# A change to a kernel

A Trainium2 kernel in raw Bass. Each change is traced through the code before it is run; then its result is given, and at the end why.

## The inputs

From the reference program:

~~~python
kernel_name = 'mk_gnn_preln_d2_gnn_r8_310ea3'
~~~

The reference program's inputs, by name, type and shape:

~~~text
x: float32 [6250, 64]
src: int32 [206250]
dst: int32 [206250]
L0_gnn_W1: float32 [64, 128]
L0_gnn_b1: float32 [128]
L0_gnn_W2: float32 [128, 128]
L0_gnn_b2: float32 [128]
L0_gnn_W3: float32 [128, 128]
L0_gnn_b3: float32 [128]
L0_gnn_W4: float32 [128, 64]
L0_gnn_b4: float32 [64]
L1_gnn_WM1: float32 [64, 128]
L1_gnn_bM1: float32 [128]
L1_gnn_WM2: float32 [128, 128]
L1_gnn_bM2: float32 [128]
L1_gnn_WM3: float32 [128, 64]
L1_gnn_bM3: float32 [64]
L1_gnn_WU1: float32 [128, 128]
L1_gnn_bU1: float32 [128]
L1_gnn_WU2: float32 [128, 128]
L1_gnn_bU2: float32 [128]
L1_gnn_WU3: float32 [128, 64]
L1_gnn_bU3: float32 [64]
~~~

## The kernel

This version passes the check below. Parts that the changes do not touch are left out, as marked.

~~~python
import numpy as np
import concourse.bass as bass
from concourse import mybir
from contextlib import ExitStack, contextmanager
FP32 = mybir.dt.float32
BF16 = mybir.dt.bfloat16
I32 = mybir.dt.int32
I16 = mybir.dt.int16
FP32R = mybir.dt.float32r
FP16 = mybir.dt.float16
U16 = mybir.dt.uint16
U8 = mybir.dt.uint8
FP8 = mybir.dt.float8e4
ALU = mybir.AluOpType
ACT = mybir.ActivationFunctionType
AX = mybir.AxisListType
P = 128
N = 6250
E = 206250
F = 64
H = 128
NW = -(-N // P)
NCH = -(-E // P)
EP = (NCH + 1) * P
NPIV = -(-NCH // P)
FAR = 64 * P
RUN = 64
NU = -(-NW // 2)
NA = NW + NW % 2
FX = F + 1
FT = F + 2
FXP = 3 * FT + 2
TAG = 8192
SMALLEST = 2.0 ** -9
FP16_OF_BF16_ONE = 1.875
GROUP = 32
GROUPS = P // GROUP
HOT_RING = 5
CNT_RING = 3
SHORT = 3
TURNS = [(0, 3), (3, 5), (5, 7)]
LAST_TURNS = [(0, 2), (2, 3), (3, 4)]
KEY_RING = 4
A_RING = 2
BYTE_RING = 2
STEP = 4
SPANS = [(0, 2)] + [(w, min(w + STEP, NW)) for w in range(2, NW, STEP)]
PIECE = 7
PIECES = NW // PIECE
BLOCK_AT = [*range(0, NW - 4, 4), NW - 2, NW]
BLOCKS = len(BLOCK_AT) - 1
FIRST_PAIR = [lo // 2 for lo, hi in SPANS]
assert 4 * 512 <= NW * (P - FX) and NW <= 49 and 2 * P * NU < FAR and NW % PIECE == 0 and NW % 4 == 1 and NW % 2
class Phase:
    def __init__(self, nc, tag, sems):
        self.nc, self.tag, self.ctx, self.sems = nc, tag, ExitStack(), sems
    def sb(self, name, shape, dt=FP32):
        return self.ctx.enter_context(self.nc.sbuf_tensor(f"{self.tag}_{name}", shape, dt))
    def ps(self, name, shape, dt=FP32):
        return self.ctx.enter_context(self.nc.psum_tensor(f"{self.tag}_{name}", shape, dt))
    def sem(self, name):
        return self.sems.enter_context(self.nc.semaphore(f"{self.tag}_{name}"))
    def __enter__(self):
        return self
    def __exit__(self, *error):
        return self.ctx.__exit__(*error)
def group_of(u):
    return max(g for g, first in enumerate(FIRST_PAIR) if first <= u)
def steps(u):
    return 8 if u == 0 else 4 if u == NU - 1 else 7
def base(u):
    return sum(steps(v) for v in range(u))
def nodes_of(u, k):
    if u == 0:
        return range(16 * k, 16 * k + 16)
    if u == NU - 1:
        return range(20 * k, min(20 * k + 20, P // 2))
    return range(20 * k - 12 * (k > SHORT), 20 * k + 20 - 12 * (k >= SHORT))
def counted_with(s):
# ... lines 80 to 88 stand in the diff
        h64 = sums[:, :, 0:F]
        xin = xres[:, :, :]
        parts_pad = sb("parts_pad", [P, NW, FXP], BF16)
        parts66 = parts_pad[:, :, 0:3 * FT].rearrange("p w (t f) -> p w t f", f=FT)
        parts64 = parts66[:, :, :, 1:F + 1]
        ramp = sb("ramp", [P, P])
        part = sb("part", [P, 1])
        node128 = sb("node128", [P, NW])
        cut = sb("cut", [P, 1])
        node = sb("node", [P, NW])
        node_half = sb("node_half", [P, NW])
        grid_lo = sb("grid_lo", [P, P], BF16)
        grid_a = sb("grid_a", [P, NA], BF16)
        ones = sb("ones", [P, P])
        tri = sb("tri", [P, P])
        ident_b = sb("ident_b", [P, P], BF16)
        minus_b = sb("minus_b", [P, P], BF16)
        small_b = sb("small_b", [P, P], BF16)
        piv = sb("piv", [P, NPIV], I16)
        piv_bits = sb("piv_bits", [P, 2, NPIV], I16)
        piv_key = sb("piv_key", [P, 2, NPIV])
        piv_lo = sb("piv_lo", [P, NPIV, P], BF16)
        piv_hi = sb("piv_hi", [P, NPIV, NW], BF16)
        hist = sb("hist", [P, NW])
        hist_sum = sb("hist_sum", [P, NW])
        ones_w = sb("ones_w", [P, NW])
        row_f = sb("row_f", [P, NW])
        row128 = sb("row128", [P, NW])
        row_i = sb("row_i", [P, NW], I32)
        rows = sb("rows", [P, NW, P], I16)
        below = piv_lo[:, 0:STEP, :]
        below_n = sb("below_n", [P, NW])
        start_i = sb("start_i", [P, NW], I32)
        tag_parts = sb("tag_parts", [P, 2, NW])
        key_bytes = sb("key_bytes", [P, BYTE_RING, 4, 2 * RUN], BF16)
        keys_t = sb("keys_t", [P, KEY_RING, 2, P, 2], BF16)
        pairs = [sb(f"cnts{i}", [P, 2, NW, P // 2], U16) for i in range(A_RING)]
        cnts = [t[:, :, :, :].bitcast(FP8) for t in pairs]
        stats = sb("stats", [P, 5, NW])
        eps = sb("eps", [P, 1])
        hot_lo = [sb(f"hot_lo{i}", [P, GROUP, P], BF16) for i in range(HOT_RING)]
        hot_a = [sb(f"hot_a{i}", [P, P, NA], FP16) for i in range(2)]
        tmp = pairs[A_RING - 1][:, :, :, :].rearrange("p t w f -> p (t w f)").bitcast(FP32).rearrange("p (w f) -> p w f", f=F)
        ps_cnt = [ph.ps(f"ps_cnt{i}", [P, 2, 512]) for i in range(CNT_RING)]
        ps_out = [ph.ps(f"ps_out{i}", [P, 2, 256]) for i in range(2)]
        ps_key = [bank[:, 0, 512 - 2 * P:512].rearrange("p (k n) -> p k n", k=2) for bank in ps_cnt]
        first_keys = [ps_key[2], ps_key[0], ps_cnt[0][:, 1, 512 - 2 * P:512].rearrange("p (k n) -> p k n", k=2)]
        ps_hist, ps_row = ps_out[1][:, 0, 0:NW], ps_out[1][:, 0, 64:64 + NW]
        consts = ph.sem("constants_ready")
        tags = ph.sem("tag_columns")
        links = ph.sem("vector_steps")
        piv_in = ph.sem("pivots_loaded")
        x_in = ph.sem("x_loaded")
        piv_hot = ph.sem("pivot_one_hots")
        hist_out = ph.sem("histogram_out")
        hist_ready = ph.sem("histogram_ready")
        ranked = ph.sem("pivots_ranked")
        rows_known = ph.sem("rows_known")
        rows_in = [ph.sem(f"rows_in{i}") for i in range(2)]
        compared = ph.sem("rows_compared")
        halves_ready = ph.sem("halves_ready")
        starts_known = ph.sem("starts_known")
        edges_in = [ph.sem(f"edges_in{g}") for g in range(len(SPANS))]
        keyed = ph.sem("keyed")
        keys_copied = ph.sem("keys_copied")
        hot_ready = ph.sem("hot_ready")
        first_turned = ph.sem("first_keys_turned")
        counted = ph.sem("counted")
        copied = ph.sem("counts_copied")
        summed_out = ph.sem("window_summed")
        totalled = ph.sem("totalled")
        stored = [ph.sem(f"stored{i}") for i in range(A_RING)]
        summed, averaged, centred, squared, squares_summed, rooted, inverted, normalized = (
            ph.sem("norm_" + n) for n in ("summed", "averaged", "centred", "squared", "squares_summed", "rooted",
                                          "inverted", "normalized"))
        part0, rest, part1, rest2, part2 = (ph.sem(n) for n in ("part0", "rest", "part1", "rest2", "part2"))
        shares = [slice(NW * i // 4, NW * (i + 1) // 4) for i in range(4)]
        def wide(row, w):
            return stats[:, row, w, None].broadcast_to([P, w.stop - w.start, F])
        def both(u):
            return min(2, NW - 2 * u)
        sevenths = [slice(q * PIECE, (q + 1) * PIECE) for q in range(PIECES)]
        def left_over(q):
            return ps_out[q % 2][:, :, :].rearrange("p t f -> p (t f)")[:, 0:PIECE * F].rearrange("p (w f) -> p w f", f=F)
        with nc.Block() as block:
            @block.sync
            def _(sp):
# ... lines 176 to 178 left out
                for u in range(NU):
                    sp.wait_ge(copied, base(u + 1))
                    for i in range(PIECES):
                        sp.dma_start(dram["counts"][i, :, 2 * u:2 * u + both(u), :],
                                     pairs[u % A_RING][:, 0:both(u), i * PIECE:(i + 1) * PIECE, :].bitcast(U8).rearrange("p w c d -> p w (c d)")
                                     ).then_inc(stored[u % A_RING], 16)
                for i in range(A_RING):
                    sp.wait_ge(stored[i], 16 * PIECES * len(range(i, NU, A_RING)))
# ... lines 187 to 199 left out
                nc.gpsimd.iota(tag_parts[:, 1, :], [[P, NW]], TAG, 0, **kw).then_inc(tags, 1)
                nc.gpsimd.memset(parts66[:, :, 2, 0:FT:F + 1], 0.0).then_inc(tags, 1)
                def gather_rows(g, lo, hi):
                    for w in range(lo, hi):
                        nc.gpsimd.indirect_dma_start(rows[:, w, :], None, a["dst_rows"],
                                                     bass.IndirectOffsetOnAxis(ap=row_i[:, w:w + 1], axis=0)
                                                     ).then_inc(rows_in[g % 2], 16)
                def gather_edges(g, lo, hi):
                    pool.wait_ge(starts_known, g + 1)
                    for w in range(lo, hi):
                        nc.gpsimd.indirect_dma_start(edges[:, w, :, :].rearrange("p e k -> p (e k)"), None, a["edges"],
                                                     bass.IndirectOffsetOnAxis(ap=start_i[:, w:w + 1], axis=0)
                                                     ).then_inc(edges_in[g], 16)
                pool.wait_ge(rows_known, 1)
                gather_rows(0, *SPANS[0])
                gather_rows(1, SPANS[1][0], SPANS[1][1] - 1)
                gather_edges(0, *SPANS[0])
                gather_rows(1, SPANS[1][1] - 1, SPANS[1][1])
                gather_rows(2, *SPANS[2])
                gather_edges(1, *SPANS[1])
                gather_rows(3, *SPANS[3])
                pool.wait_ge(tags, 3)
                for t in range(2):
                    nc.gpsimd.tensor_scalar(parts66[:, :, t, 0:FT:F + 1], tag_parts[:, t, :, None].broadcast_to([P, NW, 2]), 1 / SMALLEST,
                                            None, ALU.mult).then_inc(tags, 1)
                for g in range(2, len(SPANS)):
                    gather_edges(g, *SPANS[g])
                    if g + 2 < len(SPANS):
                        gather_rows(g + 2, *SPANS[g + 2])
            @block.vector
            def _(dve):
                v = nc.vector
                done = [0]
                def link(ins):
                    done[0] += 1
                    ins.then_inc(links, 1)
                    dve.wait_ge(links, done[0])
                def find_pivots():
                    dve.wait_ge(consts, 3)
                    v.tensor_scalar(tri[:, :], ramp[:, :], part[:, 0:1], None, ALU.is_gt)
                    v.tensor_scalar(ident_b[:, :], ramp[:, :], part[:, 0:1], None, ALU.is_equal)
                    v.tensor_scalar(minus_b[:, :], ramp[:, :], part[:, 0:1], -1.0, ALU.is_equal, ALU.mult)
                    v.tensor_scalar(small_b[:, :], ramp[:, :], part[:, 0:1], SMALLEST, ALU.is_equal, ALU.mult)
                    dve.wait_ge(piv_in, 16)
                    v.tensor_scalar(piv_bits[:, 0, :], piv[:, :], 127, None, ALU.bitwise_and)
                    link(v.tensor_scalar(piv_bits[:, 1, :], piv[:, :], 7, None, ALU.logical_shift_right))
                    link(v.tensor_copy(piv_key[:, :, :], piv_bits[:, :, :]))
                    v.tensor_tensor(piv_lo[:, :, :], ramp[:, None, :].broadcast_to([P, NPIV, P]),
                                    piv_key[:, 0, :, None].broadcast_to([P, NPIV, P]), ALU.is_equal)
                    v.tensor_tensor(piv_hi[:, :, :], ramp[:, None, 0:NW].broadcast_to([P, NPIV, NW]),
                                    piv_key[:, 1, :, None].broadcast_to([P, NPIV, NW]), ALU.is_equal).then_inc(piv_hot, 1)
                def sum_pivots():
                    dve.wait_ge(hist_out, 1)
                    link(v.tensor_copy(hist[:, :], ps_hist))
                    dve.wait_ge(consts, 9)
                    v.tensor_scalar(node_half[:, :], node[:, :], -0.5, None, ALU.add).then_inc(halves_ready, 1)
                    link(v.tensor_tensor_scan(hist_sum[:, :], ones_w[:, :], hist[:, :], 0.0, ALU.mult, ALU.add))
                    v.tensor_tensor(hist_sum[:, :], hist_sum[:, :], hist[:, :], ALU.subtract).then_inc(hist_ready, 1)
                def find_rows():
                    dve.wait_ge(ranked, 1)
                    link(v.tensor_scalar(row_f[:, :], ps_row, -1.0, 0.0, ALU.add, ALU.max))
                    v.tensor_scalar(row128[:, :], row_f[:, :], float(P), float(P // 2), ALU.mult, ALU.add)
                    v.tensor_copy(row_i[:, :], row_f[:, :]).then_inc(rows_known, 1)
                def find_starts(g):
                    lo, hi = SPANS[g]
                    dve.wait_ge(compared, hi)
                    v.scalar_tensor_tensor(start_i[:, lo:hi], below_n[:, lo:hi], 0.5, row128[:, lo:hi], ALU.mult, ALU.add).then_inc(starts_known, 1)
                def match(hot, grid, k, width, u, c, n):
                    shape = [P, n, width // 2, 2]
                    return v.tensor_tensor(hot.rearrange("p c (k t) -> p c k t", t=2),
                                           grid[:, :].rearrange("p (k t) -> p k t", t=2)[:, None, :, :].broadcast_to(shape),
                                           keys_t[:, u % KEY_RING, k, c:c + n, None, :].broadcast_to(shape), ALU.is_equal)
                def chunk_hots(u, c, n):
                    if c == 0:
                        dve.wait_ge(keys_copied, u + 1)
                        if u >= 2:
                            dve.wait_ge(counted, base(u - 1))
                    match(hot_a[u % 2][:, c:c + n, :], grid_a, 1, NA, u, c, n)
                def lane_hots(u, q):
                    s = u * GROUPS + q
# ... lines 280 to 290 stand in the diff
                def norm_mean(q):
                    dve.wait_ge(summed, q + 1)
                    v.tensor_scalar(stats[:, 1, shares[q]], stats[:, 0, shares[q]], 1.0 / F, None, ALU.mult).then_inc(averaged, 1)
                def norm_centre(q):
                    dve.wait_ge(averaged, q + 1)
                    v.tensor_tensor(h64[:, shares[q], :], xin[:, shares[q], :], wide(1, shares[q]),
                                    ALU.subtract).then_inc(centred, 1)
                def norm_squares(q):
                    dve.wait_ge(squared, q + 1)
                    v.tensor_reduce(stats[:, 2, shares[q]], tmp[:, shares[q], :], AX.X, ALU.add).then_inc(squares_summed, 1)
                def norm_invert():
                    dve.wait_ge(rooted, 1)
                    link(v.reciprocal(stats[:, 4, :], stats[:, 3, :]))
                def norm_scale(q):
                    v.scalar_tensor_tensor(h64[:, sevenths[q], :], h64[:, sevenths[q], :], 0.0, wide(4, sevenths[q]), ALU.max,
                                           ALU.mult).then_inc(normalized, 1)
                v.memset(eps[:, :], 1e-5 * SMALLEST ** 2)
                find_pivots()
                sum_pivots()
                find_rows()
                dve.wait_ge(x_in, 16)
                for q in range(4):
                    norm_total(q)
                for q in range(4):
                    norm_mean(q)
                for q in range(4):
                    norm_centre(q)
                    if q == 1:
                        find_starts(0)
                for q in range(4):
                    norm_squares(q)
                chunk_hots(0, 0, GROUP)
                lane_hots(0, 0)
                find_starts(1)
                norm_invert()
                for q in range(PIECES):
                    norm_scale(q)
                chunk_hots(0, GROUP, GROUP)
                lane_hots(0, 1)
                chunk_hots(0, 2 * GROUP, GROUP)
                lane_hots(0, 2)
                find_starts(2)
                chunk_hots(0, 3 * GROUP, GROUP)
                lane_hots(0, 3)
                for u in range(1, NU):
                    last = u == NU - 1
                    if u > 1:
                        chunk_hots(u, 0, P // 2 if last else P)
                    for q in range(GROUPS // 2 if last else GROUPS):
# ... lines 340 to 353 stand in the diff
            def _(act):
                def take_bytes(u):
                    g = group_of(u)
                    to = key_bytes[:, u % BYTE_RING, :, :].rearrange("p k (w e) -> p k w e", e=RUN)
                    source = edges[:, 2 * u:2 * u + both(u), :, :].bitcast(U8).broadcast_to([P, 2, RUN, 4])
                    act.wait_ge(edges_in[g], 16 * (SPANS[g][1] - SPANS[g][0]))
                    nc.scalar.activation(to[:, 0, :, :], source[:, :, :, 0], ACT.Identity, scale=1 / 64)
                    nc.scalar.activation(to[:, 1, :, :], source[:, :, :, 1], ACT.Identity, scale=-4.0)
                    nc.scalar.activation(to[:, 2, :, :], source[:, :, :, 0], ACT.Sign, bias=cut[:, 0:1])
                def take_distances(u):
                    to = key_bytes[:, u % BYTE_RING, 3, :].rearrange("p (w e) -> p w e", e=RUN)
                    for t in range(2):
                        w = min(2 * u + t, NW - 1)
                        last = nc.scalar.activation(to[:, t, :], edges[:, w, :, 1], ACT.Identity, bias=node128[:, w:w + 1],
                                                    scale=float(-P))
                    last.then_inc(keyed, 1)
                def copy_keys(u, b):
                    act.wait_ge(counted, b + 1)
                    if u >= KEY_RING:
                        act.wait_ge(hot_ready, GROUPS * (u - KEY_RING + 1))
                    if u < NU - 1:
                        nc.scalar.activation(keys_t[:, u % KEY_RING, :, :, :], ps_key[b % CNT_RING][:, :, :, None].broadcast_to([P, 2, P, 2]),
                                             ACT.Identity, scale=64.0).then_inc(keys_copied, 1)
                        return
                    for t in range(2):
                        e = slice(t * RUN, (t + 1) * RUN)
                        last = nc.scalar.activation(keys_t[e, u % KEY_RING, :, 0:P // 2, :],
                                                    ps_key[b % CNT_RING][e, :, t * P // 2:(t + 1) * P // 2, None].broadcast_to([RUN, 2, P // 2, 2]),
                                                    ACT.Identity, scale=64.0)
                    last.then_inc(keys_copied, 1)
                def copy_counts(u, k):
                    b = base(u) + k
                    if k == 0 and u >= A_RING:
                        act.wait_ge(stored[u % A_RING], 16 * PIECES * (u // A_RING))
                        act.wait_ge(summed_out, 2 * (u - A_RING) + 2)
                    if k == 0 and u == A_RING - 1:
                        act.wait_ge(squares_summed, 4)
                    act.wait_ge(counted, b + 1)
                    d = nodes_of(u, k)
                    to = pairs[u % A_RING][:, :, :, :]
                    if u == NU - 1:
                        to = to[:, 0, :, :].rearrange("p a (t n) -> p t a n", t=2)
                    nc.scalar.activation(to[:, :, :, d.start // 2:d.stop // 2],
                                         ps_cnt[b % CNT_RING][:, :, 0:len(d) // 2 * NW].rearrange("p t (n a) -> p t a n", a=NW),
                                         ACT.Copy, bias=0.01, scale=256 / FP16_OF_BF16_ONE).then_inc(copied, 1)
                def compare_rows(g, first=0, stop=2 * STEP):
                    lo, hi = SPANS[g]
                    act.wait_ge(rows_in[g % 2], 16 * sum(b - a for a, b in SPANS[g % 2:g + 1:2]))
                    if g:
                        act.wait_ge(compared, lo)
                    for w in range(lo + first, min(lo + stop, hi)):
                        nc.scalar.activation(below[:, w - lo, :], rows[:, w, :], ACT.Sign, bias=node_half[:, w:w + 1], scale=-1.0,
                                             accum_out=below_n[:, w:w + 1]).then_inc(compared, 1)
                def copy_first_keys(u):
                    act.wait_ge(first_turned, u + 1)
                    nc.scalar.activation(keys_t[:, u, :, :, :], first_keys[u][:, :, :, None].broadcast_to([P, 2, P, 2]),
                                         ACT.Identity, scale=64.0).then_inc(keys_copied, 1)
                def copy_first(lo, hi):
                    for k in range(lo, hi):
                        copy_counts(0, k)
                def round0(q):
                    act.wait_ge(normalized, q + 1)
                    nc.scalar.activation(parts64[:, sevenths[q], 0, 0:F], h64[:, sevenths[q], :], ACT.Identity).then_inc(part0, 1)
                def round1(q):
                    act.wait_ge(rest, q + 1)
                    nc.scalar.activation(parts64[:, sevenths[q], 1, 0:F], left_over(q), ACT.Identity).then_inc(part1, 1)
                def round2(q):
                    act.wait_ge(rest2, q + 1)
                    nc.scalar.activation(parts64[:, sevenths[q], 2, 0:F], left_over(q), ACT.Identity).then_inc(part2, 1)
                act.wait_ge(halves_ready, 1)
                nc.scalar.activation(key_bytes[:, 0, 0, 0:1], node_half[:, 0:1], ACT.Sign)
                compare_rows(0)
                for q, w in enumerate(shares):
                    act.wait_ge(centred, q + 1)
                    nc.scalar.activation(tmp[:, w, :], h64[:, w, :], ACT.Square).then_inc(squared, 1)
                act.wait_ge(consts, 9)
                take_bytes(0)
                take_distances(0)
                copy_first_keys(0)
                compare_rows(1)
# ... lines 434 to 439 left out
                round1(0)
                round0(3)
                round1(1)
                round2(0)
                compare_rows(2)
                round2(1)
                round0(4)
                take_bytes(1)
                take_distances(1)
                copy_first(2, 4)
                copy_first_keys(1)
                round1(2)
                round0(5)
                round1(3)
                round2(2)
                round2(3)
                copy_first(4, 6)
                take_bytes(2)
                take_distances(2)
                round0(6)
                round1(4)
                copy_first_keys(2)
                round1(5)
                round2(4)
                compare_rows(3)
                round2(5)
                round1(6)
                round2(6)
                copy_first(6, steps(0))
                for u in range(1, NU):
                    for k in range(steps(u)):
                        if k == SHORT and 0 < u < NU - 2:
                            copy_keys(u + 2, base(u) + k)
                        copy_counts(u, k)
                        if 0 < u < NU - 2 and k == 0:
                            take_bytes(u + 2)
                        if 0 < u < NU - 2 and k == 1:
                            take_distances(u + 2)
                        for g in range(4, len(SPANS)):
                            pair, at = compare_step(g)
                            if u == pair and 0 <= k - at < -(-(SPANS[g][1] - SPANS[g][0]) // 2):
                                compare_rows(g, 2 * (k - at), 2 * (k - at) + 2)
            @block.tensor
            def _(pe):
                def turn_keys(u, to):
                    pe.wait_ge(keyed, u + 1)
                    low, tile, top, away = (key_bytes[:, u % BYTE_RING, i, :] for i in range(4))
                    nc.tensor.matmul(to, top, minus_b[:, None, :].broadcast_to([P, 2, P]), start=True, stop=False)
                    nc.tensor.matmul(to[:, 0, :], low, ident_b[:, :], start=False, stop=False)
                    nc.tensor.matmul(to[:, 1, :], tile, ident_b[:, :], start=False, stop=False)
                    return nc.tensor.matmul(to[:, 1, :], away, ident_b[:, :], start=False, stop=True)
                def count(u, k):
                    b = base(u) + k
                    d = nodes_of(u, k)
                    if b >= CNT_RING:
                        pe.wait_ge(copied, b - CNT_RING + 1)
                    if b in (2, 6):
                        pe.wait_ge(keys_copied, 1 if b == 2 else 3)
                    if k == SHORT and 0 < u < NU - 2:
                        turn_keys(u + 2, ps_key[b % CNT_RING])
                    for odd in range(2):
                        kind = (BF16, FP16)[odd]
                        for j, c in enumerate(d[odd::2]):
                            s = u * GROUPS + c // GROUP
                            if c % GROUP == 0:
                                pe.wait_ge(hot_ready, s + 1)
                            for t in range(2):
                                e = slice(t * RUN, (t + 1) * RUN)
                                last = nc.tensor.matmul(ps_cnt[b % CNT_RING][:, t, j * NW:(j + 1) * NW],
                                                        hot_lo[s % HOT_RING][e, c % GROUP, :].bitcast(kind),
                                                        hot_a[u % 2][e, c, 0:NW].bitcast(kind),
                                                        start=(c == d[0]), stop=(c == d[-1]))
                    last.then_inc(counted, 1)
                def use(u, lo, hi):
                    for t in range(lo, hi):
                        w, c = 2 * u + t // (NW + 1), t % (NW + 1)
                        to = ps_out[u % 2][:, w % 2, 0:3 * FX].rearrange("p (t f) -> p t f", f=FX)
                        with_check = slice(w % 2, w % 2 + FX)
                        if t == 0:
                            pe.wait_ge(copied, base(u + 1))
# ... lines 520 to 526 stand in the diff
                            last = nc.tensor.matmul(to, cnts[u % A_RING][:, w % 2, c, :],
                                                    parts66[:, c, :, with_check], start=(c == 0), stop=False)
                        else:
                            last = nc.tensor.matmul(to, small_b[:, :], parts66[:, w, :, with_check],
                                                    start=False, stop=True)
                        if c == NW:
                            last.then_inc(summed_out, 1)
                pe.wait_ge(piv_hot, 1)
                for j in range(NPIV):
                    last = nc.tensor.matmul(ps_hist, piv_lo[:, j, :], piv_hi[:, j, :], start=(j == 0), stop=(j == NPIV - 1))
                last.then_inc(hist_out, 1)
                pe.wait_ge(hist_ready, 1)
                nc.tensor.matmul(ps_row, tri[:, :], hist[:, :], start=True, stop=False)
                nc.tensor.matmul(ps_row, ones[:, :], hist_sum[:, :], start=False, stop=True).then_inc(ranked, 1)
                pe.wait_ge(consts, 9)
                turn_keys(0, first_keys[0]).then_inc(first_turned, 1)
                def take_first(q):
                    pe.wait_ge(part0, q + 1)
                    if q >= 2:
                        pe.wait_ge(part2, q - 1)
                    nc.tensor.matmul(left_over(q), ident[:, :], h64[:, sevenths[q], :], start=True, stop=False)
                    nc.tensor.matmul(left_over(q), minus_b[:, :], parts64[:, sevenths[q], 0, 0:F], start=False, stop=True).then_inc(rest, 1)
                def take_second(q):
                    pe.wait_ge(part1, q + 1)
                    nc.tensor.matmul(left_over(q), minus_b[:, :], parts64[:, sevenths[q], 1, 0:F], start=False, stop=True,
                                     skip_group_check=True).then_inc(rest2, 1)
                def count_first(lo, hi):
                    for k in range(lo, hi):
                        count(0, k)
                count_first(0, 2)
                take_first(0)
                take_first(1)
                take_second(0)
                take_second(1)
                take_first(2)
                take_first(3)
                count_first(2, 4)
                pe.wait_ge(copied, 4)
                turn_keys(1, first_keys[1]).then_inc(first_turned, 1)
                take_second(2)
                take_second(3)
                count_first(4, 6)
                take_first(4)
                take_first(5)
                turn_keys(2, first_keys[2]).then_inc(first_turned, 1)
                take_second(4)
                take_second(5)
                take_first(6)
                take_second(6)
                count_first(6, steps(0))
                for u in range(1, NU):
                    for i, (lo, hi) in enumerate(TURNS if u < NU - 1 else LAST_TURNS):
                        third = 2 * (NW + 1) * i // len(TURNS), 2 * (NW + 1) * (i + 1) // len(TURNS)
                        if u == 1:
                            use(0, *third)
                        for k in range(lo, hi):
                            count(u, k)
                        if u > 1:
                            use(u - 1, *third)
                use(NU - 1, 0, both(NU - 1) * (NW + 1))
def counts_of(pattern):
    table, seen = [], {}
    for engine in pattern:
        seen[engine] = seen.get(engine, 0) + 1
        table.append((engine, seen[engine]))
    return table
RAW_RING = 4
WIDE_RING = 3
AHEAD = 2
EXPAND = counts_of(["pool"] * AHEAD + [("dve", "act")[(e % PIECES) % 2] for e in range(AHEAD, BLOCKS * PIECES)]
                   + [("dve", "act", "pool", "dve", "act", "pool", "dve")[e % PIECES] for e in range(BLOCKS * PIECES)])
LATER = BLOCKS * PIECES
ORDER = [(b, i) for b in range(BLOCKS) for i in range(PIECES)]
ORDER += [(b, i) for b in range(2) for i in range(PIECES - 1)] + [(b, PIECES - 1) for b in range(2)]
ORDER += [(b, i) for b in range(2, BLOCKS) for i in range(PIECES)]
LAST_PIECE = [LATER + ORDER[LATER:].index((b, PIECES - 1)) for b in range(BLOCKS)]
STEPS = ["m1", "m2", "m3", "ty", "w3", "w4", "tx", "th", "u3", "u2", "tu", "u1"]
def place(step, b):
    if step[0] == "u":
        return LAST_PIECE[b] + {"u1": 2, "u2": 4, "u3": 6}[step] + (b == 1)
# ... lines 607 to 626 left out
def net(nc, sems, dram, xres, sums, hT, edges, seen_sums, ident, W, Bc, left, out, hints, checked_all, general_path):
    general_sync, general_gpsimd, general_vector, general_scalar, general_tensor = general_path
    with Phase(nc, "net", sems) as ph:
        sb = ph.sb
        first = sb("first", [P, NW, 2 * H], FP32R)
        flat_sums = sums.rearrange("p w f -> p (w f)")
# ... lines 633 to 714 left out
        def features_of(w, rows):
            return flat_sums[:, w * FX + 1 - w % 2:w * FX + 1 - w % 2 + rows]
# ... lines 717 to 741 left out
        with nc.Block() as block:
# ... lines 743 to 809 left out
            def _(dve):
# ... lines 811 to 857 left out
                def centre(b):
# ... lines 859 to 862 left out
                    v.tensor_reduce(stats[:, 0, 0:n], by_turn(xres[:, w, :], b), AX.X, ALU.add).then_inc(n_sum, 1)
# ... lines 864 to 869 left out
                def sum_squares(b):
                    dve.wait_ge(n_square, b + 1)
                    v.tensor_reduce(stats[:, 2, 0:size(b)], flat(squares, b), AX.X, ALU.add).then_inc(n_sqsum, 1)
# ... lines 873 to 943 left out
                def compare():
# ... lines 945 to 949 left out
                    v.tensor_reduce(totals[:, 0:1], tally[:, 0, :], AX.X, ALU.add).then_inc(checks, 1)
# ... lines 951 to 953 left out
                    v.tensor_reduce(totals[:, 1:2], tally[:, 2, :], AX.X, ALU.add).then_inc(checked, 1)
# ... lines 955 to 1298 left out
def general(nc, sems, a, ident, W, Bc, left, out, hints, checked_all):
    with Phase(nc, "any", sems) as ph:
# ... lines 1301 to 1319 left out
        total = sb("total", [P, H])
# ... lines 1321 to 1323 left out
        ps_out = [ph.ps(f"ps_out{i}", [P, 3 * H]) for i in range(2)]
# ... lines 1325 to 1332 left out
        column_in, scattered, totalled, added = (
            [ph.sem(f"{n}{k}") for k in range(3)] for n in ("column_in", "scattered", "totalled", "added"))
# ... lines 1335 to 1337 left out
        sums = [(parts64, F, h64, True), (parts[:, :, :, :], H, feat[:, :, :], True), (parts64, F, z64, False)]
# ... lines 1339 to 1385 left out
        def general_vector(dve, flagged):
# ... lines 1387 to 1392 left out
            def normalize(k):
                wide = [P, NW, F]
                link(v.tensor_reduce(stats[:, 0, :], x[:, :, :], AX.X, ALU.add))
# ... lines 1396 to 1398 left out
                v.tensor_reduce(stats[:, 2, :], rest[:, :, 0:F], AX.X, ALU.add).then_inc(summed, 1)
# ... lines 1400 to 1408 left out
            def begin(k):
                p, width, acc, with_self = sums[k]
                for w in range(NW):
                    if with_self:
                        link(v.tensor_tensor(total[:, 0:width], p[:, w, 2, :], p[:, w, 1, :], ALU.add))
                        v.tensor_tensor(acc[:, w, :], total[:, 0:width], p[:, w, 0, :], ALU.add).then_inc(added[k], 1)
                    else:
                        link(v.memset(total[:, 0:width], 0.0))
                        v.tensor_copy(acc[:, w, :], total[:, 0:width]).then_inc(added[k], 1)
                    dve.wait_ge(added[k], w + 1)
            def add_columns(k):
                p, width, acc, with_self = sums[k]
                with dve.Fori(0, NCH) as i:
# ... lines 1422 to 1430 left out
                    for w in range(NW):
                        dve.wait_ge(scattered[k], i * NW + (w + 1))
                        v.tensor_reduce(total[:, 0:width],
                                        ps_out[w % 2][:, 0:3 * width].rearrange("p (t f) -> p f t", f=width), AX.X,
                                        ALU.add).then_inc(totalled[k], 1)
                        dve.wait_ge(totalled[k], i * NW + (w + 1))
                        v.tensor_tensor(acc[:, w, :], acc[:, w, :], total[:, 0:width], ALU.add).then_inc(added[k], 1)
# ... lines 1438 to 1474 left out
        def general_scalar(act, flagged, before):
# ... lines 1476 to 1478 left out
            def take(k):
                width = sums[k][1]
# ... lines 1481 to 1501 left out
        def general_tensor(pe, flagged):
            def add_columns(k):
                p, width, acc, with_self = sums[k]
                with pe.Fori(0, NCH) as i:
# ... lines 1506 to 1511 left out
                    for w in range(NW):
                        pe.wait_ge(added[k], i * NW + (NW + max(w - 1, 0)))
                        nc.tensor.matmul(ps_out[w % 2][:, 0:3 * width], dst_hot[:, w, :], message[:, 0:3 * width],
# ... lines 1515 to 1543 left out
def gnn(nc, a, out):
    with ExitStack() as ctx:
# ... lines 1546 to 1553 left out
        sums = hT[:, NW * (P - FX):NW * P].rearrange("p (w f) -> p w f", f=FX)
# ... lines 1555 to 1606 left out
        build(nc, ctx, dram, a, xres, sums, edges, seen_sums, ident, load_rest)
        checked_all = ctx.enter_context(nc.semaphore("checked_all"))
        general_path = general(nc, ctx, a, ident, W, Bc, left, out, hints, checked_all)
        net(nc, ctx, dram, xres, sums, hT, edges, seen_sums, ident, W, Bc, left, out, hints, checked_all, general_path)
# ... lines 1611 to 1631 left out
~~~

## The check

Each version is built for the chip and then run in the instruction-level simulator with its race detector on. The run must end, and the outputs must be finite and agree with the reference within bounds. A version can fail by a data race, a semaphore race, a deadlock, NaN or inf, wrong values, a read of memory that it has not written, or a refusal by the build. The simulator fills memory that was never written with NaN and refuses most reads of bytes that still belong to an earlier tile.

## Change 1, to the kernel above

~~~diff
--- before.py
+++ after.py
@@ -80,9 +80,9 @@
     u, q = divmod(s, GROUPS)
     return base(u) + 1 + max(k for k in range(steps(u)) if nodes_of(u, k).start < GROUP * (q + 1))
 def compare_step(g):
-    return {4: (2, 1)}.get(g, (FIRST_PAIR[g] - 5, 1))
+    return {4: (2, 1), 5: (4, 1)}.get(g, (FIRST_PAIR[g] - 6, 1))
 def starts_at(g):
-    return {3: (1, 3)}.get(g, (FIRST_PAIR[g] - 4, 1))
+    return {3: (1, 3), 4: (3, 1), 5: (5, 1)}.get(g, (FIRST_PAIR[g] - 5, 1))
 def build(nc, sems, dram, a, xres, sums, edges, seen_sums, ident, load_rest):
     with Phase(nc, "build", sems) as ph:
         sb = ph.sb
@@ -280,11 +280,9 @@
                     if s >= HOT_RING:
                         dve.wait_ge(counted, counted_with(s - HOT_RING))
                     match(hot_lo[s % HOT_RING][:, :, :], grid_lo, 0, P, u, GROUP * q, GROUP).then_inc(hot_ready, 1)
-                def total_pair(u):
-                    n = both(u)
-                    dve.wait_ge(summed_out, 2 * u + n)
-                    v.tensor_reduce(sums[:, 2 * u:2 * u + n, :],
-                                    ps_out[u % 2][:, 0:n, 0:3 * FX].rearrange("p w (t f) -> p w f t", t=3), AX.X,
+                def total(w):
+                    dve.wait_ge(summed_out, 2 * (w // 2) + both(w // 2))
+                    v.tensor_reduce(sums[:, w, :], ps_out[w // 2 % 2][:, w % 2, 0:3 * FX].rearrange("p (t f) -> p f t", t=3), AX.X,
                                     ALU.add).then_inc(totalled, 1)
                 def norm_total(q):
                     v.tensor_reduce(stats[:, 0, shares[q]], xin[:, shares[q], :], AX.X, ALU.add).then_inc(summed, 1)
@@ -340,14 +338,16 @@
                         if u == 1:
                             chunk_hots(u, GROUP * q, GROUP)
                         lane_hots(u, q)
-                        if q == 0 and u >= 3:
-                            total_pair(u - 3)
+                        if q in (0, 2) and u >= 3:
+                            total(2 * (u - 3) + q // 2)
                         for g in range(3, len(SPANS)):
                             if (u, q) == starts_at(g):
                                 find_starts(g)
-                for u in range(NU - 3, NU):
-                    total_pair(u)
-                dve.wait_ge(totalled, NU)
+                    if last:
+                        total(2 * (u - 3) + 1)
+                for w in range(2 * (NU - 3), NW):
+                    total(w)
+                dve.wait_ge(totalled, NW)
                 v.tensor_copy(seen_sums[:, 0:NW:2, :], sums[:, 0:NW:2, 0:1])
                 link(v.tensor_copy(seen_sums[:, 1:NW:2, :], sums[:, 1:NW:2, F:FX]))
             @block.scalar
@@ -520,7 +520,7 @@
                             if u == 0:
                                 pe.wait_ge(tags, 5)
                             if u >= 2:
-                                pe.wait_ge(totalled, u - 1)
+                                pe.wait_ge(totalled, 2 * (u - 1))
                         if u == 0 and t < NW and c % PIECE == 0:
                             pe.wait_ge(part2, c // PIECE + 1)
                         if c < NW:
~~~

### Trace

1. The hunks in order.
 - `compare_step`: g=5 is pinned to (4, 1) and the later groups use `FIRST_PAIR[g] - 6`. This moves ACT's `compare_rows` and touches `rows`, `below`, `below_n`, `compared`, `rows_in`.
 - `starts_at`: g=4 and g=5 are pinned and the later groups use `FIRST_PAIR[g] - 5`. This moves DVE's `find_starts` and touches `start_i`, `starts_known`.
 - `total_pair(u)` becomes `total(w)`. It reduces one window from `ps_out[w // 2 % 2][:, w % 2, ...]` into `sums[:, w, :]`, with one `totalled` increment per window.
 - The DVE loop calls `total` at q=0 and q=2, calls one extra after the last pair, runs a tail over windows and waits for `totalled` at NW.
 - PE's `use` waits for `2 * (u - 1)` in place of `u - 1`.

2. Constants. NW=49 and NU=25. SPANS is (0,2), (2,6), (6,10) up to (46,49), 13 groups. FIRST_PAIR is 0,1,3,5,7,9,11,13,15,17,19,21,23.
 Old compares for g=4..12 sat at u=2,4,6,8,...,18; new ones sit at 2,4,5,7,9,11,13,15,17.
 Old starts for g=3..12 sat at 1,3,5,7,...,19; new ones sit at 1,3,5,6,8,10,12,14,16,18.
 g=4 and g=5 keep their places, and g from 6 onward moves one pair earlier. All places are distinct and ascending, and all lie in 1..NU-2, so `if u == pair` meets each one. Those pairs have 7 steps, so k=1 and k=2 exist. For g=12 of size 3, ceil(3/2)=2 trips give windows 46,47 and then 48.

3. Can an earlier compare wait for rows that have not been requested? Pool issues `gather_rows(g + 2, ...)` after `gather_edges(g)`, which waits `starts_known, g + 1`. So compare g needs find_starts(g-2).
 - g=6, at ACT (5,1), needs starts(4) at DVE (3,1).
 - g=7, at (7,1), needs starts(5) at (5,1).
 - g=8, at (9,1), needs starts(6) at (6,1).
 - g=12, at (17,1), needs starts(10) at (14,1).
 Each is at least two pairs earlier. The shared `rows_in[g % 2]` stays clean: group g+2 is requested only after starts(g), which waits `compared, hi`, and so after ACT consumed group g. No mixed increments can meet the wait.

4. Can DVE stall in `find_starts(g)`, moved to (U,1)? It waits `compared, hi`, supplied by ACT at (U-1, k=2).
 For g=6 that is DVE (6,1) against ACT (5,2), reached after `copy_counts(5,0..2)`. Those need PE counts 5,0..2, whose hot tiles DVE made during pair 5. ACT's `summed_out, 2 * (u - A_RING) + 2` for u=5 is 8, meaning use(3), run in PE iteration 4. The `stored` wait depends on SP, whose store loop waits only for copies.
 For g=4 at DVE (3,1), ACT (2,2) is needed, and its summed_out wait is 2, from use(0). No cycle through these.

5. The consumer deadline for edges. `take_bytes(u + 2)` first needs group g at u = FIRST_PAIR[g]-2. Starts now come at FIRST_PAIR[g]-5, so for g=6 at 6 against 9. `start_i`, `below_n`, `rows` and `edges` have a separate column per window, so moving earlier overwrites nothing live. `below` is an output scratch that only ACT writes here, guarded by `act.wait_ge(compared, lo)`.

6. Does every window get exactly one total? For u=3..23, q=0 and q=2 give windows 2(u-3) and 2(u-3)+1, that is 0..41. At u=24 only q=0,1 run, so q=0 gives 42, and the q=2 call is missing; `total(2 * (u - 3) + 1)` under `if last` supplies 43. The tail `range(2 * (NU - 3), NW)` is 44..48. That is 49 in ascending order, which meets `dve.wait_ge(totalled, NW)`.

7. The wait inside `total`. w=0 and w=1 wait for 2, w=43 waits for 44, and w=48 waits for 2*24+1=49. `use` increments once per window at `c == NW`, in order, and use(24) handles one window, so 49 is reached. Both windows of a pair wait for the whole pair, which matters because both live in one 2 KiB bank: [P,2,256] fp32. Could PE write that bank during either read? The bank's next writer is use(u+2).

8. PE's guard there. `pe.wait_ge(totalled, 2 * (u - 1))` in use(u) needs windows 0..2u-3, the last being the odd window of pair u-2. For u=2 it needs 2, windows 0 and 1; for u=24 it needs 46, windows 0..45. Increments come from DVE alone in program order, and they are attached to the reduces, so the count means both reads of the bank have completed. No PSUM conflict remains.

9. The odd total is now later, at q=2: does that close a cycle? In PE iteration U, the turn-0 counts k=0..2 cover nodes 0..59 and need lane hots q=0,1 only. Then use(U-1) waits for total(2(U-3)+1), which DVE issues after lane_hots(U,2). That lane tile has s=4U+2 and waits `counted_with(4U-3)`, pair U-1 q=1: the last k with start below 64 is k=3 (start 60), so base(U-1)+4, already counted in iteration U-1. The total itself waits for use(U-3), from iteration U-2. Example U=3: total(0) at q=0, starts(4) at q=1, total(1) at q=2; none needs use(2). DVE gets through.

10. The last iteration, U=24. PE counts k=0,1 over nodes 0..39, then use(23) waits for 44. DVE makes lane tiles 96 and 97; the latter needs `counted_with(92)` from pair 23. Then total(42) and total(43) wait for 44 from use(21). After that total(44) and total(45) wait for 46 from use(22), run in iteration 23, and release use(24). Totals 46 and 47 follow use(23), and 48 follows use(24). It ends.

11. Operand form. The input [P,195] viewed "p (t f) -> p f t" with t=3 is [P,65,3], and reducing the innermost axis leaves [P,65], matching `sums[:, w, :]`. It is one PSUM input on VectorE, which the Trainium skill's PSUM page permits. The three blocks are summed as before. `w // 2 % 2` parses as (w//2)%2, the same bank as `use` writes.

12. `sums` also holds `h64`. Could total(1) overwrite features still being read? PE's last reader is take_first(6), and ACT's is round0(6), which take_first waits on by `part0`. Both precede the use(0) increments that total waits for. The final copies to `seen_sums` come after the wait for 49. Later readers in lines left out cannot be judged, but the block's end state is unchanged.

13. Weighing. The semaphore rescaling agrees at producer, consumer and final wait, the short last pair is handled, and the earlier compare schedule keeps its sources ahead. The riskiest new access is the odd window's later read of `ps_out`, closed by `pe.wait_ge(totalled, 2 * (u - 1))`. The forecast is a pass.

Verdict before the run: it passes the check (chance of passing: 93 in 100).

### Result

The version passed the check. It also gave the right result on a Trainium2 chip.

## Why change 1 passed

A near version failed with a data race:

~~~text
PsumBankConflict: PSUM bank conflict (core 0): DVE READ(build_ps_out1) and the earlier PE WRITE(build_ps_out1) both use PSUM bank 7, partitions 0-31, and nothing orders them: the earlier instruction is PE instruction #1009 and engine DVE is only synchronized with PE instructions through #990.
Prior Instruction I-2945 :  PE Matmult out=[dt.float32@build_ps_out1_set+256:[[512, 128], [1, 195]]] in=[dt.bfloat16@build_parts_pad_set+6801:[[9800, 128], [66, 3], [1, 65]], dt.float8e4@build_cnts1_set+10624:[[12544, 128], [1, 128]]] start_tensor_calc=False stop_tensor_calc=False tile_size=(128, 128) tile_position=(0, 0) 
[cut]
~~~

From that version to this one:

~~~diff
--- before.py
+++ after.py
@@ -282,5 +282,5 @@
                     match(hot_lo[s % HOT_RING][:, :, :], grid_lo, 0, P, u, GROUP * q, GROUP).then_inc(hot_ready, 1)
                 def total(w):
-                    dve.wait_ge(summed_out, w + 1)
+                    dve.wait_ge(summed_out, 2 * (w // 2) + both(w // 2))
                     v.tensor_reduce(sums[:, w, :], ps_out[w // 2 % 2][:, w % 2, 0:3 * FX].rearrange("p (t f) -> p f t", t=3), AX.X,
                                     ALU.add).then_inc(totalled, 1)
~~~

The weak place is the split of `total_pair(u)` into `total(w)`. Both windows of a pair share one PSUM bank: `ps_out` is `[P, 2, 256]` fp32, 2 KiB per partition. PE writes the even half, then the odd. An even reduce released after its own window alone would read the bank while PE writes the other half.

The line that holds is `dve.wait_ge(summed_out, 2 * (w // 2) + both(w // 2))`: each reduce waits for the whole pair. The old `2 * u + n` gave the same protection.

The near version had `w + 1`, and its run raised `PsumBankConflict` on bank 7. The PE write is at `build_ps_out1_set+256`, the odd half. Its operand offsets, 6801 = 34*200 + 1 and 10624 = 6272 + 34*128, put it at c=34 of an odd window. DVE was synchronized only through #990, and the write is #1009. The printed part of the message does not name the DVE instruction, but only an even window's reduce fits: for an odd window, `w + 1` already counts the whole pair.

The deciding rule is the PSUM page's: two engines on one bank and quadrant collide even at disjoint columns. The message applies the same rule.

On the other side, `pe.wait_ge(totalled, 2 * (u - 1))` keeps `use(u)` out until both reduces of pair u-2 have finished. Both runs reported for this version, simulator and chip, came out right.

The trace in hindsight. The forecast was right. Step 7 decided it: both windows "live in one 2 KiB bank", so each reduce must wait for the pair; the near version's run confirms that. Step 8 closed the opposite order, and steps 9 and 10 the possible cycles. Recounted: windows 0 to 48 each totalled once; use(24) needs 46; `counted_with(4U-3)` is base(U-1)+4; compares for g=4 to 12 at 2, 4, 5, 7, 9, 11, 13, 15, 17. One slip of order is in step 10: `total(42)` comes between lane tiles 96 and 97, not after both. It does no harm, because use(21), for which it waits, ran in PE iteration 22. The result settles the doubt about moved compares and starts deadlocking. Step 12 left later readers of `sums` to omitted lines; the right outputs cover them for this test. Step 13 ranks the odd window's later read, closed by PE's guard, as the riskiest access, though the near failure lay in DVE's wait of step 7.

To carry over. When one PSUM reduce over a pair of windows is split into one per window, check that each reduce still waits for the last matmul into the whole bank, not just into its own half, and that the writer's wait counts the new increments.
